# A change to a kernel

A Trainium2 kernel in Tile. Each change is traced through the code before it is run; then its result is given, and at the end why.

## The kernel

This version passes the check below. Parts that the changes do not touch are left out, as marked.

~~~python
from contextlib import ExitStack
import concourse.bass as bass
import concourse.tile as tile
from concourse import mybir
from concourse.masks import make_identity
from concourse._compat import with_exitstack
F32 = mybir.dt.float32
I32 = mybir.dt.int32
SP = mybir.EngineType.SP
PE = mybir.EngineType.PE
ACT = mybir.EngineType.Activation
DVE = mybir.EngineType.DVE
POOL = mybir.EngineType.Pool
AF = mybir.ActivationFunctionType
ALU = mybir.AluOpType
AX = mybir.AxisListType
PSUM = bass.MemoryType.PSUM
DRAM = bass.MemoryType.DRAM
P = 128
LN_EPS = 1e-5
@with_exitstack
def flamingo_gated_layer(
    ctx: ExitStack,
    tc: tile.TileContext,
    x: bass.AP,
    x_t: bass.AP,
    context_t: bass.AP,
    g_xattn: bass.AP,
    g_ffn: bass.AP,
    wq_t: bass.AP,
    wk_t: bass.AP,
    wv: bass.AP,
    gate_w: bass.AP,
    gate_b: bass.AP,
    w1: bass.AP,
    w2: bass.AP,
    w3: bass.AP,
    b_all: bass.AP,
    out: bass.AP,
):
    nc = tc.nc
    B, S, D = x.shape
    E = gate_w.shape[1]
    NT = B * S
    NC = D // P
    G = 512
    NG = NT // G
    TG = G // P
# ... lines 49 to 55 stand in the diff
    K = 2
# ... lines 57 to 65 stand in the diff
    x_f = x.flatten_outer_dims()
    x_ct = x_t.rearrange("(c p) n -> p c n", p=P)
    c_ct = context_t.rearrange("(c p) n -> p c n", p=P)
    o_f = out.flatten_outer_dims()
    const = ctx.enter_context(tc.tile_pool(name="const", bufs=1))
    resid = ctx.enter_context(tc.tile_pool(name="resid", bufs=1))
    stat = ctx.enter_context(tc.tile_pool(name="stat", bufs=3))
    dram = ctx.enter_context(tc.tile_pool(name="dram", bufs=1, space=DRAM))
    xg = [resid.tile([P, TG, D], F32, tag=f"x{g}", name=f"x{g}") for g in range(NG)]
    def load_value(src, low, high, why, behind=None):
        loads, values = nc.values_load_multi_w_load_instructions(
            src, engines=[SP], min_val=low, max_val=high,
            skip_runtime_bounds_check_because=why, bass_reorder=False,
        )
        if behind is not None:
            for ins in loads:
                tc.add_manual_dep(
                    ins.ins, behind.ins.name,
                    mybir.DependencyInfo(
                        mybir.DependencyClass.NoSync, mybir.DependencyReason.DATA
                    ),
                    reason="registers are few",
                )
        return values[0]
    def load_on_all(src, low, high, why):
        _, values = nc.values_load_multi_w_load_instructions(
            src, engines=[PE, DVE, ACT, POOL, SP], min_val=low, max_val=high,
            skip_runtime_bounds_check_because=why, bass_reorder=False,
        )
        return values[0]
    def load_x(g):
        nc.sync.dma_start(
            xg[g], x_f[g * G : (g + 1) * G, :].rearrange("(t p) d -> p t d", p=P)
        )
    ident = const.tile([P, P], F32, name="ident")
    make_identity(nc, ident)
    neg_half = const.tile([P, TG], F32, name="neg_half")
    nc.gpsimd.memset(neg_half, -0.5)
    rank = const.tile([P, 1, E], F32, name="rank")
    for e in range(E):
        nc.gpsimd.memset(rank[:, :, e : e + 1], float(E - e))
    ones = const.tile([P, P], F32, name="ones")
    nc.gpsimd.memset(ones, 1.0)
    before = const.tile([P, P], F32, name="before")
# ... lines 110 to 114 left out
    first = const.tile([P, E], F32, name="first")
    nc.gpsimd.iota(
        first, [[CAP, E]], base=0, channel_multiplier=0, allow_small_or_imprecise_dtypes=True
    )
    nc.vector.tensor_copy(head, first)
    g_raw = const.tile([P, 2], F32, name="g_raw")
    nc.scalar.dma_start(g_raw[:, 0:1], g_xattn.partition_broadcast(P))
    nc.scalar.dma_start(g_raw[:, 1:2], g_ffn.partition_broadcast(P))
    gate = const.tile([P, 2], F32, name="gate")
    nc.scalar.activation(gate, g_raw, AF.Tanh)
    EP = P // TG
    gw = const.tile([P, NC, EP], F32, name="gw")
    nc.gpsimd.memset(gw, 0.0)
    nc.scalar.dma_start(gw[:, :, :E], gate_w.rearrange("(c p) e -> p c e", p=P))
    gb = const.tile([BG * EP, 1], F32, name="gb")
    nc.gpsimd.memset(gb, 0.0)
    for b in range(BG):
        nc.scalar.dma_start(gb[b * EP : b * EP + E, :], gate_b.unsqueeze(1))
    picked = const.tile([P, NTT, EP], F32, name="picked")
    nc.gpsimd.memset(picked, 0.0)
    pickedT = const.tile([P, NG, P], F32, name="pickedT")
    vpart = const.tile([P, NC, NB], F32, name="vpart")
    pairs = const.tile([P, NTT, K, 2], I32, name="pairs")
    nc.gpsimd.iota(
        pairs[:, :, :, 0], [[P, NTT], [0, K]], base=0, channel_multiplier=1,
    )
# ... lines 141 to 146 stand in the diff
            st = stat.tile([P, 6], F32, tag="bn", name="bn")
            nc.vector.bn_stats(st, xg[g][:, t, :])
            nc.vector.bn_aggr(mv[:, t, :], st)
        return mv
    def deviations(mv, tag, times=1.0):
        veps = stat.tile([P, TG], F32, tag="veps", name="veps")
        nc.vector.tensor_scalar(veps, mv[:, :, 1], LN_EPS, times, ALU.add, ALU.mult)
        rstd = stat.tile([P, TG], F32, tag=f"rstd{tag}", name="rstd")
        nc.gpsimd.tensor_tensor(rstd, veps, neg_half, ALU.pow)
        return rstd
    gat = ctx.enter_context(tc.tile_pool(name="gat", bufs=1))
    tabs = ctx.enter_context(tc.tile_pool(name="tabs", bufs=1))
    none = gat.tile([P, ROWS // P, 2], I32, tag="xq", name="none")
    nc.gpsimd.memset(none[:, :, 0], NT)
    nc.gpsimd.memset(none[:, :, 1], 0)
    zeros = gat.tile([1, D], F32, tag="xnT", name="zeros")
    nc.gpsimd.memset(zeros, 0.0)
    def clear_lists():
        nc.sync.dma_start(lists.rearrange("(p r) k -> p r k", p=P), none)
        nc.sync.dma_start(tokens[NT:, :], zeros)
    rows1 = ctx.enter_context(tc.tile_pool(name="rows1", bufs=2))
# ... lines 168 to 174 stand in the diff
            )
            n0 = s.g * G + t * P
            nc.sync.dma_start(tokens[n0 : n0 + P, :], xn)
        s.xq = gat.tile([P, G // SQ, P], F32, tag="xq", name="xq")
        mine = tokens[s.g * G : (s.g + 1) * G, :]
        for q in range(4):
            nc.sync.dma_start(
                s.xq[q * SQ : (q + 1) * SQ],
# ... lines 183 to 189 stand in the diff
            out.rearrange("p c (t b) -> p t c b", b=SQ),
            quarters.rearrange("p t (c a) -> p t c a", a=SQ),
        )
    def logits(s):
        lp = ps_t.tile([P, S], F32, tag="pt", name="pt")
        for c in range(NC):
            for b in range(BG):
                nc.tensor.matmul(
                    lp[b * EP : (b + 1) * EP, :], gw[:, c, :],
                    s.xnT[:, c, b * S : (b + 1) * S],
# ... lines 200 to 207 stand in the diff
        nc.scalar.activation(pr, pr, AF.Exp, bias=nmax, accum_out=tot)
# ... lines 209 to 223 stand in the diff
        )
        shape = [P, TG, E]
        rank_bc = rank.broadcast_to(shape)
        left, s.hots = probs, []
        mine = pairs[:, s.g * TG : (s.g + 1) * TG, :, :].bitcast(F32)
        for i in range(K):
            top = mine[:, :, i, 1:2]
            nc.vector.tensor_reduce(top, left, AX.X, ALU.max)
            key = stat.tile(shape, F32, tag="key", name="key")
            nc.vector.tensor_tensor(key, left, top.broadcast_to(shape), ALU.is_equal)
            nc.vector.tensor_tensor(key, key, rank_bc, ALU.mult)
            best = stat.tile([P, TG, 1], F32, tag="best", name="best")
            nc.vector.tensor_reduce(best, key, AX.X, ALU.max)
            hot = stat.tile(shape, F32, tag=f"hot{i}", name=f"hot{i}")
            nc.vector.tensor_tensor(hot, rank_bc, best.broadcast_to(shape), ALU.is_equal)
            s.hots.append(hot)
            if i + 1 < K:
                left = stat.tile(shape, F32, tag="left", name="left")
# ... lines 242 to 254 stand in the diff
            nc.vector.tensor_tensor(head, cps[:, 1, t, :], head, ALU.add)
        for i in range(K):
            nc.vector.tensor_tensor(s.hots[i], s.hots[i], slot, ALU.mult)
            row = stat.tile([P, TG, 1], F32, tag=f"row{i}", name=f"row{i}")
            nc.vector.tensor_reduce(row, s.hots[i], AX.X, ALU.add)
            idx = stat.tile([P, TG], I32, tag=f"idx{i}", name=f"idx{i}")
            nc.vector.tensor_copy(idx, row.rearrange("p t o -> p (t o)"))
            for t in range(TG):
                at = bass.IndirectOffsetOnAxis(ap=idx[:, t : t + 1], axis=0)
                ins = nc.gpsimd.indirect_dma_start(
# ... lines 265 to 271 stand in the diff
    steps = tabs.tile([P, 1, NS], F32, name="steps")
    nc.gpsimd.iota(
        steps, [[0, 1], [SB, NS]], base=0, channel_multiplier=0,
        allow_small_or_imprecise_dtypes=True,
    )
    number = tabs.tile([P, NB, 1], F32, name="number")
    nc.gpsimd.iota(
        number, [[1, NB], [0, 1]], base=0, channel_multiplier=0,
        allow_small_or_imprecise_dtypes=True,
    )
    own = tabs.tile([P, NB, E], F32, name="own")
    table = tabs.tile([1, 2, NB], I32, name="table")
    def tabulate(begin, b0, n, whole):
        size = tabs.tile([P, E, 1], F32, tag="size", name="size")
        nc.vector.tensor_tensor(size, head.unsqueeze(2), begin.unsqueeze(2), ALU.subtract)
        if whole:
            nc.vector.tensor_scalar(size, size, float(1 - SB), None, ALU.add)
        shape = [P, E, NS]
        more = tabs.tile(shape, F32, tag="more", name="more")
        nc.vector.tensor_tensor(
            more, size.broadcast_to(shape), steps.broadcast_to(shape), ALU.is_gt
        )
        blocks = tabs.tile([P, E, 1], F32, tag="blocks", name="blocks")
        nc.vector.tensor_reduce(blocks, more, AX.X, ALU.add)
        until = tabs.tile([P, E + 1], F32, tag="until", name="until")
        nc.vector.memset(until, 0.0)
        for e in range(E):
            nc.vector.tensor_tensor(
                until[:, e + 1 : e + 2], until[:, e : e + 1], blocks[:, e, :], ALU.add
            )
        past = tabs.tile([P, NB, E + 1], F32, tag="past", name="past")[:, :n, :]
        shape = [P, n, E + 1]
        nc.vector.tensor_tensor(
            past, number[:, :n, :].broadcast_to(shape),
            until.unsqueeze(1).broadcast_to(shape), ALU.is_ge,
        )
        mine = own[:, b0 : b0 + n, :]
        nc.vector.tensor_tensor(mine, past[:, :, :E], past[:, :, 1:], ALU.subtract)
        shape = [P, n, E]
        base = tabs.tile([P, 1, E], F32, tag="base", name="base")
        nc.vector.scalar_tensor_tensor(
            base[:, 0, :], until[:, :E], -float(SB), begin, ALU.mult, ALU.add
        )
        nc.vector.tensor_scalar(base, base, -float(ZROW), None, ALU.add)
        at = tabs.tile([P, NB, E], F32, tag="at", name="at")[:, :n, :]
        nc.vector.scalar_tensor_tensor(
            at, number[:, :n, :].broadcast_to(shape), float(SB), base.broadcast_to(shape),
            ALU.mult, ALU.add,
        )
        nc.vector.tensor_tensor(at, at, mine, ALU.mult)
        place = tabs.tile([P, 2, NB, 1], F32, tag="place", name="place")[:, :, :n, :]
        nc.vector.tensor_reduce(place[:, 0], at, AX.X, ALU.add)
        nc.vector.tensor_scalar(place[:, 0], place[:, 0], float(ZROW), None, ALU.add)
        nc.vector.scalar_tensor_tensor(
            at, rank.broadcast_to(shape), -1.0, mine, ALU.mult, ALU.mult
        )
        nc.vector.tensor_reduce(place[:, 1], at, AX.X, ALU.add)
        nc.vector.tensor_scalar(
            place[:, 1], place[:, 1], float(E), float(E - 1), ALU.add, ALU.min
        )
        nc.vector.tensor_copy(
# ... lines 333 to 353 stand in the diff
        return load_value(
            table[:, 0, b : b + 1], 0, ZROW, "an entry of a list, or ZROW", behind
        )
# ... lines 357 to 420 stand in the diff
            return src.rearrange("(c p) o -> p c o", p=P)
        def projections():
            for c in range(NC):
                nc.sync.dma_start(wq_sb[:, c, :], weight(wq_t)[:, c, :])
                nc.sync.dma_start(wk_sb[:, c, :], weight(wk_t)[:, c, :])
        def inputs(g):
            xT = xTs[g % 2]
            nc.sync.dma_start(xT, x_ct[:, :, g * G : (g + 1) * G])
            ctxT = ctxTs[g % 2]
            nc.sync.dma_start(ctxT, c_ct[:, :, g * G : (g + 1) * G])
            load_x(g)
            return xT, ctxT
        def merge():
            pss = [ps_m.tile([P, D], F32, tag="mm", name="mm") for _ in range(NC)]
            for c in range(NC):
                mean = stat.tile([P, 1], F32, tag="wmean", name="wmean")
                nc.vector.tensor_reduce(mean, wq_sb[:, c, :], AX.X, ALU.add)
                nc.vector.tensor_scalar(mean, mean, 1.0 / D, None, ALU.mult)
                nc.vector.tensor_scalar(
                    wq_sb[:, c, :], wq_sb[:, c, :], mean, None, ALU.subtract
                )
                for dc in range(NC):
                    nc.tensor.matmul(
                        pss[dc], wq_sb[:, c, dc * P : (dc + 1) * P], wk_sb[:, c, :],
                        start=(c == 0), stop=(c == NC - 1),
                    )
            for dc in range(NC):
                nc.scalar.copy(m_sb[:, dc, :], pss[dc])
        exps_out = [
            [dram.tile([S, S], F32, name=f"exps{i}{b}") for b in range(BG)] for i in range(2)
        ]
        class Group:
            pass
        def begin(g):
            s = Group()
            s.g = g
            s.xT, s.ctxT = inputs(g)
            return s
        def scales(s):
            s.scale = deviations(norms(s.g, "a"), "a", float(D))
        def query(s, oc):
            ps = ps_m.tile([P, G], F32, tag="mm", name="mm")
            for c in range(NC):
                nc.tensor.matmul(
                    ps, m_sb[:, c, oc * P : (oc + 1) * P], s.xT[:, c, :],
                    start=(c == 0), stop=(c == NC - 1),
                )
            nc.scalar.copy(qT[:, oc, :], ps)
        def scores(s, b):
            if b == 0:
                s.exps, s.coefs = [], []
            sc = ps_s.tile([P, ST, S], F32, tag="sc", name="sc")
            for t in range(ST):
                q0 = b * S + t * P
                for c in range(NC):
                    nc.tensor.matmul(
                        sc[:, t, :], qT[:, c, q0 : q0 + P],
# ... lines 478 to 483 left out
            own = s.scale[:, b * ST : (b + 1) * ST]
# ... lines 485 to 487 left out
            for t in range(ST):
                nc.scalar.activation(
                    ex[:, t, :].rearrange("p (q k a) -> p k q a", q=4, a=SQ),
                    sc[:, t, :].rearrange("p (k q a) -> p k q a", q=4, a=SQ), AF.Exp,
                    bias=nbias[:, t : t + 1], scale=own[:, t : t + 1],
                    accum_out=tot[:, t : t + 1],
# ... lines 494 to 496 left out
        def weigh(s):
            for b in range(BG):
# ... lines 499 to 501 left out
                nc.vector.tensor_scalar(coef, inv, gate[:, 0:1], None, ALU.mult)
                s.coefs[b] = coef
        def values(s, t):
            if t == 0:
                s.v = acts.tile([P, TG, D], F32, tag="v", name="v")
            ps = ps_m.tile([P, D], F32, tag="mm", name="mm")
            for c in range(NC):
                nc.tensor.matmul(
                    ps, s.ctxT[:, c, t * P : (t + 1) * P], wv_sb[:, c, :],
                    start=(c == 0), stop=(c == NC - 1),
                )
            nc.scalar.copy(s.v[:, t, :], ps)
        def send_exps(s, b):
# ... lines 515 to 518 left out
            eq = work.tile([P, S // SQ, S // 4], F32, tag="eq", name="eq")
            for q in range(4):
                nc.sync.dma_start(
                    eq[q * SQ : (q + 1) * SQ],
                    away[:, q * S // 4 : (q + 1) * S // 4].rearrange("(t p) k -> p t k", p=SQ),
                )
            s.eqs.append(eq)
        def turn_exps(s, b):
            eT = work.tile([P, ST, S], F32, tag="eT", name="eT")
            turn_quarters(eT, s.eqs[b])
            s.eT.append(eT)
        def mix(s):
            s.mv = stat.tile([P, TG, 2], F32, tag="mvb", name="mv")
            for t in range(TG):
                b, own = divmod(t, ST)
                ps = ps_m.tile([P, D], F32, tag="mm", name="mm")
                for k in range(ST):
                    nc.tensor.matmul(
                        ps, s.eT[b][:, k, own * P : (own + 1) * P], s.v[:, b * ST + k, :],
                        start=(k == 0), stop=(k == ST - 1),
                    )
                row = xg[s.g][:, t, :]
                nc.vector.scalar_tensor_tensor(
                    row, ps, s.coefs[b][:, own : own + 1], row, ALU.mult, ALU.add
                )
                st = stat.tile([P, 6], F32, tag="bn", name="bn")
                nc.vector.bn_stats(st, row)
                nc.vector.bn_aggr(s.mv[:, t, :], st)
            s.rstd = deviations(s.mv, "b")
        with tc.manual_schedule(engines={PE, ACT, DVE, SP}):
            projections()
            now = begin(0)
            nc.sync.dma_start(wv_sb, weight(wv))
            clear_lists()
            merge()
            scales(now)
            for oc in range(NC):
                query(now, oc)
            last, who, rows = None, {}, {}
# ... lines 558 to 567 stand in the diff
                send_exps(now, 1)
# ... lines 569 to 586 stand in the diff
                        lists_a.rearrange("(p r) k -> p r k", p=P),
                        lists.rearrange("(p r) k -> p r k", p=P),
                    )
# ... lines 590 to 596 stand in the diff
                normalise(now)
                scales(after)
                turn_rows(now)
                for oc in range(NC):
# ... lines 601 to 702 stand in the diff
            n = 1
            for d in shape:
                n *= d
            names = "abcd"[: len(shape)]
            used[i] += n
            return rooms[i][:, used[i] - n : used[i]].rearrange(
                f"p ({' '.join(names)}) -> p {' '.join(names)}", **dict(zip(names, shape))
            )
        def summed(parts, owners):
            n = parts.shape[2]
            shape = [P, NC, E, n]
            by = top(0, *shape[1:])
            nc.vector.tensor_tensor(
                by, parts.unsqueeze(2).broadcast_to(shape),
                owners.rearrange("p b e -> p e b").unsqueeze(1).broadcast_to(shape), ALU.mult,
            )
            total = top(1, NC, E)
            nc.vector.tensor_reduce(total, by, AX.X, ALU.add)
            return total
        most = summed(vpart[:, :, : NF - 1], own[:, : NF - 1, :])
        rest = summed(vpart[:, :, NF - 1 :], own[:, NF - 1 :, :])
        vT = top(1, NC, TG, EP)
        nc.gpsimd.memset(vT, 0.0)
        shape = [P, NC, TG, E]
        nc.vector.tensor_tensor(
# ... lines 728 to 734 stand in the diff
            )
        v_sb = top(1, D)
# ... lines 737 to 743 stand in the diff
                strip = slice(t * EP, (t + 1) * EP)
                nc.tensor.matmul(
                    ps, pickedT[strip, g, :], v_sb[strip, :], start=True, stop=True
# ... lines 747 to 755 stand in the diff
            queue.dma_start(
                o_f[g * G : (g + 1) * G, :].rearrange("(t p) d -> p t d", p=P), xg[g]
            )
_INS = [
    "x", "x_t", "ctx_t", "g_xattn", "g_ffn", "wq_t", "wk_t", "wv",
    "L0_ffn_gate_w", "L0_ffn_gate_b", "L0_ffn_w1", "L0_ffn_w2", "L0_ffn_w3", "b_all",
]
_OUT = (16, 256, 512)
def kernel(**inputs):
# ... lines 765 to 768 left out
    b_all = _np.stack([_np.asarray(inputs[f"L0_ffn_b{i}"]) for i in (1, 2, 3)], axis=1)
    b_all = b_all.reshape(b_all.shape[0], 3, -1, P).transpose(0, 3, 1, 2)
    inputs["b_all"] = b_all.reshape(b_all.shape[0], P, -1)
# ... lines 772 to 783 left out
    for name in _INS:
        a = _np.ascontiguousarray(inputs[name])
        arrays[f"in_{name}"] = a
        args.append(
            nc.dram_tensor(f"in_{name}", a.shape, mybir.dt.from_np(a.dtype), kind="ExternalInput").ap()
        )
    args.append(nc.dram_tensor("out_0", _OUT, F32, kind="ExternalOutput").ap())
# ... lines 791 to 794 left out
~~~

## The check

Each version is built for the chip and then run in the instruction-level simulator with its race detector on. The run must end, and the outputs must be finite and agree with the reference within bounds. A version can fail by a data race, a semaphore race, a deadlock, NaN or inf, wrong values, a read of memory that it has not written, or a refusal by the build. The simulator fills memory that was never written with NaN and refuses most reads of bytes that still belong to an earlier tile. Tile gives a tile its slot at its first write; tiles of one tag take their slots in the order in which the code first writes them, while other ready work may be reordered; a deadlock over slots is found when the kernel is built.

## Change 1, to the kernel above

~~~diff
--- before.py
+++ after.py
@@ -49,7 +49,8 @@
     BG = G // S
     ST = S // P
     NTT = NT // P
-    SB = 264
+    H = 264
+    SB = 2 * H
     SQ = P // 4
     SBT = -(-SB // SQ)
     SL = SBT * SQ
@@ -57,9 +58,10 @@
     NF = -(-NT * K // SB)
     NB = (NT * K + E * (SB - 1)) // SB
     NS = -(-NT // SB)
-    NA = 6
-    GA = NG - 2
+    NA, GA = 3, NG - 2
+    NM, GM = 5, NG - 1
     assert GA * G * K >= NA * SB + E * (SB - 1)
+    assert GM * G * K >= NM * SB + E * (SB - 1)
     CAP = NT + SB
     ZROW = E * CAP
     ROWS = -(-(ZROW + SL) // P) * P
@@ -141,6 +143,7 @@
     tokens = dram.tile([NT + 1, D], F32, name="tokens")
     lists = dram.tile([ROWS, 2], I32, name="lists")
     lists_a = dram.tile([ROWS, 2], I32, name="lists_a")
+    lists_m = dram.tile([ROWS, 2], I32, name="lists_m")
     def norms(g, tag):
         mv = stat.tile([P, TG, 2], F32, tag=f"mv{tag}", name="mv")
         for t in range(TG):
@@ -168,7 +171,7 @@
     ps_t = ctx.enter_context(tc.tile_pool(name="ps_t", bufs=2, space=PSUM))
     def normalise(s):
         for t in range(TG):
-            xn = gat.tile([P, D], F32, tag="xn", name="xn", bufs=5)
+            xn = gat.tile([P, D], F32, tag="xn", name="xn", bufs=4)
             nc.vector.tensor_scalar(
                 xn, xg[s.g][:, t, :], s.mv[:, t, 0:1], s.rstd[:, t : t + 1],
                 ALU.subtract, ALU.mult,
@@ -183,7 +186,7 @@
                 mine[:, q * P : (q + 1) * P].rearrange("(t p) d -> p t d", p=SQ),
             )
     def turn_rows(s):
-        s.xnT = gat.tile([P, NC, G], F32, tag="xnT", name="xnT")
+        s.xnT = gat.tile([P, NC, SL], F32, tag="xnT", name="xnT")[:, :, :G]
         turn_quarters(s.xnT, s.xq)
     def turn_quarters(out, quarters):
         nc.vector.transpose(
@@ -200,8 +203,10 @@
                     start=(c == 0), stop=(c == NC - 1),
                 )
         n = BG * EP
-        pr = gat.tile([n, S], F32, tag="pr", name="pr")
-        nc.scalar.activation(pr, lp[:n, :], AF.Identity, bias=gb)
+        s.pr = gat.tile([n, S], F32, tag="pr", name="pr")
+        nc.scalar.activation(s.pr, lp[:n, :], AF.Identity, bias=gb)
+    def soften(s):
+        n, pr = BG * EP, s.pr
         nmax = stat.tile([n, 1], F32, tag="gmax", name="gmax")
         nc.vector.tensor_reduce(nmax, pr, AX.X, ALU.max, negate=True)
         tot = stat.tile([n, 1], F32, tag="gtot", name="gtot")
@@ -209,15 +214,16 @@
         inv = stat.tile([n, 1], F32, tag="ginv", name="ginv")
         nc.vector.reciprocal(inv, tot)
         nc.vector.tensor_scalar(pr, pr, inv, None, ALU.mult)
-        s.pr = pr
-    def choose(s):
-        pt = ps_t.tile([P, ST, BG, EP], F32, tag="pt", name="pt")
+    def show_probs(s):
+        pt = s.pt = ps_t.tile([P, ST, BG, EP], F32, tag="pt", name="pt")
         n = BG * EP
         for t in range(ST):
             nc.tensor.transpose(
                 pt[:, t].rearrange("p b e -> p (b e)"), s.pr[:, t * P : (t + 1) * P],
                 ident[:n, :n],
             )
+    def choose(s):
+        pt = s.pt
         probs = stat.tile([P, TG, E], F32, tag="probs", name="probs")
         nc.vector.tensor_copy(
             probs.rearrange("p (b t) e -> p t b e", b=BG), pt[:, :, :, :E]
@@ -242,13 +248,16 @@
                 nc.vector.scalar_tensor_tensor(left, hot, -2.0, probs, ALU.mult, ALU.add)
         both = picked[:, s.g * TG : (s.g + 1) * TG, :E]
         nc.vector.tensor_tensor(both, s.hots[0], s.hots[1], ALU.add)
-    def place(s):
+    def count(s):
         both = picked[:, s.g * TG : (s.g + 1) * TG, :]
-        cps = ps_t.tile([P, 2, TG, E], F32, tag="pt", name="pt")
+        cps = s.cps = ps_t.tile([P, 2, TG, E], F32, tag="pt", name="pt")
         nc.tensor.matmul(cps[:, 0], before, both[:, :, :E], start=True, stop=True)
         nc.tensor.matmul(cps[:, 1], ones, both[:, :, :E], start=True, stop=True)
         tps = ps_t.tile([P, P], F32, tag="pt", name="pt")
         nc.tensor.transpose(tps, both.rearrange("p t e -> p (t e)"), ident)
+        nc.scalar.copy(pickedT[:, s.g, :], tps)
+    def place(s):
+        cps = s.cps
         slot = stat.tile([P, TG, E], F32, tag="slot", name="slot")
         for t in range(TG):
             nc.vector.tensor_tensor(slot[:, t, :], cps[:, 0, t, :], head, ALU.add)
@@ -265,7 +274,6 @@
                     out=lists, out_offset=at, in_=pairs[:, s.g * TG + t, i, :], in_offset=None
                 )
                 apart("lists", ins)
-        nc.scalar.copy(pickedT[:, s.g, :], tps)
     def apart(group, ins):
         tc.declare_no_dep(ins.ins, group=group, reason="the rows are different")
         tc.add_to_no_dep_group(group, ins.ins)
@@ -333,21 +341,29 @@
             table[:, :, b0 : b0 + n], place[:1].rearrange("p k b o -> p k (b o)")
         )
         return until
+    def untaken(n):
+        taken = tabs.tile([P, E, 1], F32, tag="taken", name="taken")
+        nc.vector.tensor_reduce(
+            taken, own[:, :n, :].rearrange("p b e -> p e b"), AX.X, ALU.add
+        )
+        begin = tabs.tile([P, E], F32, tag="begin", name="begin")
+        nc.vector.scalar_tensor_tensor(
+            begin, taken.rearrange("p e o -> p (e o)"), float(SB), first, ALU.mult, ALU.add
+        )
+        return begin
     def tabulate_early():
         tabulate(first, 0, NA, True)
+    def tabulate_more():
+        tabulate(untaken(NA), NA, NM - NA, True)
     def tabulate_rest():
-        taken = tabs.tile([P, E, 1], F32, name="taken")
-        nc.vector.tensor_reduce(
-            taken, own[:, :NA, :].rearrange("p b e -> p e b"), AX.X, ALU.add
-        )
-        begin = tabs.tile([P, E], F32, name="begin")
-        nc.vector.scalar_tensor_tensor(
-            begin, taken.rearrange("p e o -> p (e o)"), float(SB), first, ALU.mult, ALU.add
-        )
-        until = tabulate(begin, NA, NB - NA, False)
+        until = tabulate(untaken(NM), NM, NB - NM, False)
         extra = tabs.tile([1, 1], I32, name="extra")
-        nc.vector.tensor_scalar(extra, until[:1, E:], -float(NF - NA), None, ALU.add)
+        nc.vector.tensor_scalar(extra, until[:1, E:], -float(NF - NM), None, ALU.add)
         return extra
+    def lists_of(b):
+        return lists_a if b < NA else lists_m if b < NM else lists
+    def groups_of(b):
+        return GA if b < NA else GM if b < NM else NG
     issued = []
     def load_start(b):
         behind = issued[-1] if issued else None
@@ -357,64 +373,77 @@
     def load_tokens(b):
         r = load_start(b)
         who = tabs.tile([SQ, SBT, 2], I32, tag="who", name="who", bufs=4)
-        src = lists_a if b < NA else lists
+        src = lists_of(b)
         ins = nc.sync.dma_start(
             who, src[bass.ds(r, SL), :].rearrange("(t p) k -> p t k", p=SQ)
         )
         issued.append(ins)
         return who
+    class Rows:
+        pass
     def gather(b, who):
-        def keep(ins):
-            if b < NA:
-                tc.keep_in_program_order(ins)
-        at = tabs.tile([P, SBT], I32, tag="quarter", name="quarter", bufs=2)
+        r = Rows()
+        r.b, r.next = b, 0
+        r.at = tabs.tile([P, SBT], I32, tag="quarter", name="quarter", bufs=2)
         for q in range(4):
-            keep(nc.gpsimd.tensor_scalar(
-                at[q * SQ : (q + 1) * SQ, :], who[:, :, 0], 4.0, float(q), ALU.mult, ALU.add
+            tc.keep_in_program_order(nc.gpsimd.tensor_scalar(
+                r.at[q * SQ : (q + 1) * SQ, :], who[:, :, 0], 4.0, float(q), ALU.mult, ALU.add
             ))
-        if b < NA:
-            keep(nc.gpsimd.tensor_scalar(at, at, 4.0 * GA * G - 1, None, ALU.min))
-        rows = rows1.tile([P, SBT, P], F32, tag="xr", name="xr")
-        src = (tokens[: GA * G, :] if b < NA else tokens).rearrange("n (q d) -> (n q) d", q=4)
-        for t in range(SBT):
-            keep(nc.gpsimd.indirect_dma_start(
-                out=rows[:, t, :], out_offset=None, in_=src,
-                in_offset=bass.IndirectOffsetOnAxis(ap=at[:, t : t + 1], axis=0),
+        if b < NM:
+            tc.keep_in_program_order(nc.gpsimd.tensor_scalar(
+                r.at, r.at, 4.0 * groups_of(b) * G - 1, None, ALU.min
             ))
-        return rows
-    def turn(rows):
-        xT = rows1.tile([P, NC, SL], F32, tag="xT", name="xT")
-        turn_quarters(xT, rows)
-        return xT
-    def load_expert(b):
+        r.rows = rows1.tile([P, SBT, P], F32, tag="xr", name="xr")
+        return r
+    def fetch(r, until=SBT):
+        src = (tokens[: groups_of(r.b) * G, :] if r.b < NM else tokens).rearrange(
+            "n (q d) -> (n q) d", q=4
+        )
+        for t in range(r.next, until):
+            tc.keep_in_program_order(nc.gpsimd.indirect_dma_start(
+                out=r.rows[:, t, :], out_offset=None, in_=src,
+                in_offset=bass.IndirectOffsetOnAxis(ap=r.at[:, t : t + 1], axis=0),
+            ))
+        r.next = until
+    def turn(xT, r, i):
+        n = NC // 2
+        turn_quarters(
+            xT[:, i * n : (i + 1) * n, :], r.rows[:, :, i * n * SQ : (i + 1) * n * SQ]
+        )
+    class Expert:
+        pass
+    def open_expert(b):
+        x = Expert()
         behind = issued[-1] if issued else None
-        e = load_value(
+        x.e = load_value(
             table[:, 1, b : b + 1], 0, E - 1, "clamped to the last expert", behind
         )
-        ws = []
-        bias = tabs.tile([P, 3 * NC], F32, tag="bias", name="bias", bufs=3)
-        nc.sync.dma_start(bias, b_all[bass.ds(e, 1)].rearrange("o p c -> p (o c)"))
-        for w in (w1, w2, w3):
-            t = wide_tile("w_e")
-            ins = nc.sync.dma_start(
-                t, w[bass.ds(e, 1)].rearrange("o (c p) f -> p (o c) f", p=P)
-            )
-            ws.append(t)
+        x.bias = tabs.tile([P, 3 * NC], F32, tag="bias", name="bias", bufs=3)
+        nc.sync.dma_start(x.bias, b_all[bass.ds(x.e, 1)].rearrange("o p c -> p (o c)"))
+        x.ws, x.sums = [], []
+        return x
+    def load_layer(x):
+        t = raw.tile([P, NC, D], F32, tag="w", name="w_e")
+        w = (w1, w2, w3)[len(x.ws)]
+        ins = nc.sync.dma_start(
+            t, w[bass.ds(x.e, 1)].rearrange("o (c p) f -> p (o c) f", p=P)
+        )
+        x.ws.append(t)
         issued.append(ins)
-        return ws, bias
-    held, weights = {}, {}
-    wide = ctx.enter_context(tc.tile_pool(name="wide", bufs=6))
-    def wide_tile(name):
-        return wide.tile([P, NC, D], F32, tag="wide", name=name)
+    raw = ctx.enter_context(tc.tile_pool(name="raw", bufs=3))
+    weights = {}
+    held = {}
     with (
+        tc.tile_pool(name="wide", bufs=1) as wide,
         tc.tile_pool(name="acts", bufs=1) as acts,
         tc.tile_pool(name="work", bufs=2) as work,
         tc.tile_pool(name="ps_m", bufs=4, space=PSUM) as ps_m,
         tc.tile_pool(name="ps_s", bufs=2, space=PSUM) as ps_s,
     ):
-        xTs, ctxTs = [wide_tile("xT0"), None], [wide_tile("ctxT0"), None]
-        m_sb, xTs[1] = wide_tile("m_sb"), wide_tile("xT1")
-        qT, ctxTs[1] = wide_tile("qT"), wide_tile("ctxT1")
+        wide_sb = [wide.tile([P, NC, D], F32, name=f"wide{i}") for i in range(3)]
+        early = [raw.tile([P, NC, D], F32, tag="w", name=f"early{i}") for i in range(3)]
+        xTs, ctxTs = [early[0], early[1]], [wide_sb[0], wide_sb[1]]
+        qT, m_sb = wide_sb[2], early[2]
         wq_sb, wk_sb = xTs[1], qT
         wv_sb = acts.tile([P, NC, D], F32, name="wv_sb")
         def weight(src):
@@ -558,10 +587,10 @@
             for g in range(NG):
                 after = None
                 if g + 1 == NG:
-                    for b in range(3):
+                    for b in range(NA):
                         who[b] = load_tokens(b)
-                    for b in range(2):
-                        rows[b] = gather(b, who[b])
+                    rows[0] = gather(0, who[0])
+                    fetch(rows[0])
                 scores(now, 0)
                 send_exps(now, 0)
                 scores(now, 1)
@@ -569,18 +598,24 @@
                 if g + 1 < NG:
                     after = begin(g + 1)
                 else:
-                    weights[0] = load_expert(0)
+                    weights[0] = open_expert(0)
+                    load_layer(weights[0])
                 if last:
                     logits(last)
+                    soften(last)
                 weigh(now)
                 values(now, 0)
                 values(now, 1)
                 if last:
+                    show_probs(last)
                     choose(last)
+                if not after:
+                    load_layer(weights[0])
                 turn_exps(now, 0)
                 values(now, 2)
                 turn_exps(now, 1)
                 if last:
+                    count(last)
                     place(last)
                 if g == GA:
                     nc.sync.dma_start(
@@ -590,7 +625,17 @@
                     tabulate_early()
                 values(now, 3)
                 if not after:
-                    held[0] = turn(rows[0])
+                    nc.sync.dma_start(
+                        lists_m.rearrange("(p r) k -> p r k", p=P),
+                        lists.rearrange("(p r) k -> p r k", p=P),
+                    )
+                    tabulate_more()
+                    load_layer(weights[0])
+                    rows[1] = gather(1, who[1])
+                    fetch(rows[1], 4)
+                    held[0] = gat.tile([P, NC, SL], F32, tag="xnT", name="xnT")
+                    for i in range(2):
+                        turn(held[0], rows[0], i)
                 mix(now)
                 if not after:
                     break
@@ -601,102 +646,208 @@
                     query(after, oc)
                 last, now = now, after
     with (
-        tc.tile_pool(name="hid", bufs=1) as hid,
-        tc.tile_pool(name="rows2", bufs=2) as rows2,
-        tc.tile_pool(name="ps_f", bufs=4, space=PSUM) as ps_f,
-        tc.tile_pool(name="ps_x", bufs=2, space=PSUM) as ps_x,
+        tc.tile_pool(name="hid", bufs=3) as hid,
+        tc.tile_pool(name="comb", bufs=1) as comb,
+        tc.tile_pool(name="rows2", bufs=1) as rows2,
+        tc.tile_pool(name="ps_f", bufs=2, space=PSUM) as ps_f,
     ):
+        def hidden(name):
+            return hid.tile([P, NC, SL], F32, tag="h", name=name)
+        def pair(tag):
+            return [ps_f.tile([P, H], F32, tag=tag, name=f"ps_{tag}") for _ in range(2)]
         def load_weights(b):
             r = load_start(b)
             wbc = rows2.tile([P, SB, 2], I32, tag="wbc", name="wbc")
-            src = lists_a if b < NA else lists
             ins = nc.sync.dma_start(
                 wbc.rearrange("p r k -> p (r k)"),
-                src[bass.ds(r, SB), :].rearrange("r k -> (r k)").partition_broadcast(P),
+                lists_of(b)[bass.ds(r, SB), :].rearrange("r k -> (r k)").partition_broadcast(P),
             )
             issued.append(ins)
             return wbc[:, :, 1].bitcast(F32)
-        def layer(w_sb, src, put):
-            for oc in range(NC):
-                ps = ps_f.tile([P, SB], F32, tag="ff", name="ff")
-                for c in range(NC):
-                    nc.tensor.matmul(
-                        ps, w_sb[:, c, oc * P : (oc + 1) * P], src[:, c, :SB],
-                        start=(c == 0), stop=(c == NC - 1),
-                    )
-                put(oc, ps)
-        def experts(b, xT, ws, bias, wbc):
-            h1 = hid.tile([P, NC, SB], F32, tag="h1", name="h1")
-            h2 = hid.tile([P, NC, SB], F32, tag="h2", name="h2")
-            def act(i, oc, dst, ps):
+        def add(out, a, b):
+            nc.vector.tensor_tensor(out, a, b, ALU.add)
+        def sub(out, a, b):
+            nc.vector.tensor_tensor(out, a, b, ALU.subtract)
+        def part(w, i, j):
+            n, d = NC // 2, D // 2
+            return w[:, n * j : n * (j + 1), d * i : d * (i + 1)]
+        def sums(x):
+            w = x.ws[len(x.sums)]
+            s = comb.tile([P, 3, NC // 2, D // 2], F32, tag="s", name="s", bufs=2)
+            s2, s3, s4 = s[:, 0], s[:, 1], s[:, 2]
+            sub(s3, part(w, 0, 0), part(w, 1, 0))
+            add(part(w, 1, 0), part(w, 1, 0), part(w, 1, 1))
+            sub(s2, part(w, 1, 0), part(w, 0, 0))
+            sub(s4, part(w, 0, 1), s2)
+            x.sums.append((part(w, 1, 0), s2, s3, s4))
+        def layer(x, i, src, early=(), late=()):
+            w = x.ws[i]
+            s1, s2, s3, s4 = x.sums[i]
+            def half(a, j):
+                return src[:, 2 * a : 2 * a + 2, j * H : (j + 1) * H]
+            t1, t2, t3, t4 = (
+                comb.tile([P, 2, H], F32, tag=f"t{n}", name=f"t{n}") for n in range(4)
+            )
+            u2, u3 = (comb.tile([P, 2, H], F32, tag=f"u{n}", name=f"u{n}") for n in range(2))
+            sub(t1, half(0, 1), half(0, 0))
+            sub(t2, half(1, 1), t1)
+            sub(t3, half(1, 1), half(0, 1))
+            sub(t4, half(1, 0), t2)
+            for work in early:
+                work()
+            dst = hidden("h")
+            def product(ps, a, b, first):
+                for o in range(2):
+                    for k in range(2):
+                        nc.tensor.matmul(
+                            ps[o], a[:, k, o * P : (o + 1) * P], b[:, k, :],
+                            start=(first and k == 0), stop=(k == 1),
+                            skip_group_check=True,
+                        )
+            def out(a, j, o):
+                return dst[:, 2 * a + o, j * H : (j + 1) * H]
+            def put(a, j, o, ps):
+                c = i * NC + 2 * a + o
                 nc.scalar.activation(
-                    dst, ps, AF.Relu, bias=bias[:, i * NC + oc : i * NC + oc + 1]
-                )
-            def put3(oc, ps):
-                y = rows2.tile([P, SB], F32, tag="y", name="y", bufs=3)
-                act(2, oc, y, ps)
-                wy = rows2.tile([P, SB], F32, tag="wy", name="wy", bufs=2)
-                nc.vector.scalar_tensor_tensor(
-                    wy, y, 1.0, wbc, ALU.mult, ALU.mult, accum_out=vpart[:, oc, b : b + 1],
-                )
-            layer(ws[0], xT, lambda oc, ps: act(0, oc, h1[:, oc, :], ps))
+                    out(a, j, o), ps, AF.Relu, bias=x.bias[:, c : c + 1]
+                )
+            ps_x, ps_w, ps_z = pair("x"), pair("w"), pair("z")
+            product(ps_x, part(w, 0, 0), half(0, 0), True)
+            for o in range(2):
+                nc.scalar.copy(ps_w[o], ps_x[o])
+            product(ps_z, s1, t1, True)
+            product(ps_x, s2, t2, False)
+            for o in range(2):
+                nc.scalar.copy(u2[:, o, :], ps_x[o])
+            product(ps_w, part(w, 0, 1), half(1, 0), False)
+            for o in range(2):
+                put(0, 0, o, ps_w[o])
+            ps_y = pair("w")
+            for o in range(2):
+                add(ps_y[o], ps_z[o], u2[:, o, :])
+            product(ps_x, s3, t3, False)
+            for o in range(2):
+                nc.scalar.copy(u3[:, o, :], ps_x[o])
+                add(out(1, 1, o), ps_z[o], u3[:, o, :])
+                put(1, 1, o, out(1, 1, o))
+            product(ps_y, s4, half(1, 1), False)
+            for o in range(2):
+                put(0, 1, o, ps_y[o])
+            for work in late:
+                work()
+            product(ps_x, part(w, 1, 1), t4, False)
+            for o in range(2):
+                put(1, 0, o, ps_x[o])
+            return dst
+        pending = []
+        def flush(n):
+            for work in pending[:n]:
+                work()
+            del pending[:n]
+        def value(b, oc, y, wbc):
+            row = y[:, oc, :SB]
+            nc.vector.scalar_tensor_tensor(
+                row, row, 1.0, wbc, ALU.mult, ALU.mult, accum_out=vpart[:, oc, b : b + 1]
+            )
+        def one(b, after, extra={}):
+            x = weights[b]
+            if len(x.ws) < 3:
+                load_layer(x)
+            if b + 2 < after and b + 2 in who:
+                rows[b + 2] = gather(b + 2, who[b + 2])
+                fetch(rows[b + 2])
+            h = layer(
+                x, 0, held[b],
+                [lambda: flush(2), lambda: sums(x)] + extra.get("early0", []),
+                [lambda: flush(2)] + extra.get("late0", []),
+            )
             yield
-            layer(ws[1], h1, lambda oc, ps: act(1, oc, h2[:, oc, :], ps))
-            yield
-            layer(ws[2], h2, put3)
-        def one(b, after):
             wbc = load_weights(b)
-            if b + 2 < after:
-                rows[b + 2] = gather(b + 2, who[b + 2])
             if b + 1 < after:
-                weights[b + 1] = load_expert(b + 1)
-            if b + 3 < after:
-                who[b + 3] = load_tokens(b + 3)
-            layers = experts(b, held[b], *weights[b], wbc)
-            next(layers)
-            yield
-            next(layers)
+                weights[b + 1] = open_expert(b + 1)
+                load_layer(weights[b + 1])
+            h = layer(
+                x, 1, h, [lambda: sums(x)] + extra.get("early1", []), extra.get("late1", [])
+            )
             yield
             if b + 1 < after:
-                held[b + 1] = turn(rows[b + 1])
-            for _ in layers:
-                pass
+                load_layer(weights[b + 1])
+            if b + 3 < after and b + 3 not in (NM, NM + 1):
+                who[b + 3] = load_tokens(b + 3)
+            if b + 1 < after:
+                held[b + 1] = hidden("xT")
+                h = layer(
+                    x, 2, h,
+                    [
+                        lambda: turn(held[b + 1], rows[b + 1], 0),
+                        lambda: sums(weights[b + 1]),
+                    ],
+                    [lambda: turn(held[b + 1], rows[b + 1], 1)],
+                )
+            else:
+                h = layer(x, 2, h)
+            for oc in range(NC):
+                pending.append(lambda oc=oc: value(b, oc, h, wbc))
         def run(steps):
             for _ in steps:
                 pass
-        with tc.manual_schedule(engines={PE, ACT, DVE, SP}):
+        ORDER = {PE, ACT, DVE, SP}
+        with tc.manual_schedule(engines=ORDER):
+            fetch(rows[1])
+            for ps in pair("w"):
+                nc.tensor.matmul(ps, ident, held[0][:, 0, :H], start=True, stop=True)
+            sums(weights[0])
             nc.vector.memset(vpart[:, :, NF:], 0.0)
-            block = one(0, NF + 1)
+            run(one(0, NF, {
+                "late0": [lambda: normalise(now)], "late1": [lambda: turn_rows(now)],
+            }))
+            logits(now)
+            block = one(1, NF, {
+                "early0": [lambda: soften(now)], "early1": [lambda: choose(now)],
+            })
             next(block)
-            normalise(now)
+            show_probs(now)
+            run(block)
+            block = one(2, NF, {"early1": [lambda: place(now)]})
             next(block)
+            count(now)
             run(block)
-            turn_rows(now)
-            block = one(1, NF + 1)
+            extra = []
+            block = one(3, NF, {"early1": [lambda: extra.append(tabulate_rest())]})
             next(block)
-            logits(now)
             next(block)
-            choose(now)
+            for b in range(NM, NM + 2):
+                who[b] = load_tokens(b)
+            rows[NM] = gather(NM, who[NM])
+            fetch(rows[NM])
             run(block)
-            place(now)
-            extra = tabulate_rest()
-        with tc.manual_schedule(engines={PE}):
-            for b in range(2, NA):
-                run(one(b, NF + 1))
-        count = load_on_all(extra, 0, NB - NF, "blocks beyond those of any routing")
-        with tc.manual_schedule(engines={PE}):
-            for b in range(NA, NF):
-                run(one(b, NF + 1))
-        for n in tc.Switch(count, NB - NF + 1):
+            for b in range(4, NM):
+                run(one(b, NF))
+        extras = load_on_all(extra[0], 0, NB - NF, "blocks beyond those of any routing")
+        with tc.manual_schedule(engines=ORDER):
+            for b in range(NM, NF):
+                run(one(b, NF))
+            flush(NC)
+        for n in tc.Switch(extras, NB - NF + 1):
             issued.clear()
-            with tc.manual_schedule(engines={PE}):
-                if n > 1:
-                    who[NF + 1] = load_tokens(NF + 1)
-                    rows[NF + 1] = gather(NF + 1, who[NF + 1])
-                if n > 2:
-                    who[NF + 2] = load_tokens(NF + 2)
+            with tc.manual_schedule(engines=ORDER):
+                ahead = range(NF, min(NF + 3, NF + n))
+                for b in ahead:
+                    who[b] = load_tokens(b)
+                for b in ahead[:2]:
+                    rows[b] = gather(b, who[b])
+                    fetch(rows[b])
+                for b in ahead[:1]:
+                    weights[b] = open_expert(b)
+                    load_layer(weights[b])
+                    load_layer(weights[b])
+                    sums(weights[b])
+                    held[b] = hidden("xT")
+                    for i in range(2):
+                        turn(held[b], rows[b], i)
                 for b in range(NF, NF + n):
                     run(one(b, NF + n))
+                flush(NC)
         rooms = [gat.tile([P, NC * D], F32, tag=tag, name="room") for tag in ("xq", "xnT")]
         used = [0, 0]
         def top(i, *shape):
@@ -728,7 +879,7 @@
             vT[:, :, :, :E], most.unsqueeze(2).broadcast_to(shape),
             rest.unsqueeze(2).broadcast_to(shape), ALU.add,
         )
-        vps = ps_x.tile([P, D], F32, tag="px", name="px")
+        vps = ps_t.tile([P, D], F32, tag="pt", name="vps")
         for c in range(NC):
             nc.tensor.transpose(
                 vps[:, c * P : (c + 1) * P], vT[:, c].rearrange("p t e -> p (t e)"), ident
@@ -737,7 +888,7 @@
         nc.vector.tensor_scalar(v_sb, vps, gate[:, 1:2], None, ALU.mult)
         for g in range(NG):
             for t in range(TG):
-                pool, tag = ((ps_f, "ff"), (ps_x, "px"), (ps_f, "ff"), (ps_t, "pt"))[t]
+                pool, tag = ((ps_f, "x"), (ps_f, "z"), (ps_f, "w"), (ps_t, "pt"))[t]
                 ps = pool.tile(
                     [P, D], F32, tag=tag, name="out_ps"
                 )
@@ -747,9 +898,9 @@
                 )
                 row = xg[g][:, t, :]
                 if t == TG - 1:
-                    add = rows2.tile([P, D], F32, tag="add", name="add", bufs=2)
-                    nc.scalar.copy(add, ps)
-                    nc.gpsimd.tensor_tensor(row, row, add, ALU.add)
+                    more = hid.tile([P, D], F32, tag="h", name="more")
+                    nc.scalar.copy(more, ps)
+                    nc.gpsimd.tensor_tensor(row, row, more, ALU.add)
                 else:
                     nc.vector.tensor_tensor(row, ps, row, ALU.add)
             queue = nc.scalar if g % 2 else nc.sync
~~~

### Trace

1. Hunks in order.
 - Constants: SB 264→528 with H=264. NA=3/GA, NM=5/GM. lists_m added.
 - gat: xn bufs 5→4; xnT widened to SL and sliced.
 - Router: logits, soften, show_probs, choose, count and place are split. Tag pt is held across the splits.
 - untaken and tabulate_more are added. Gather and fetch are split; tag xr has bufs 2.
 - Experts: open_expert and load_layer, on pool raw (3 slots).
 - Phase one: xTs and m_sb in raw, ctxTs and qT in wide.
 - Phase two: hid (3), comb, rows2 (1), ps_f tags x, w, z (2 each). The layer becomes a 2x2 fast product.
 - Tail: vps in pt, out_ps in x, z, w, pt, and `more` in hid.

2. Constants. The output is 16×256×512, so NT=4096, NG=8, NC=4, SQ=32. SBT=17, SL=544, NF=16. E is not printed. With E=8 the asserts read 6144≥1584+4216=5800 and 7168≥2640+4216=6856, and NB=23. Both hold.

3. Is the block product right? With A the transposed weight, `part(w, i, j)` is A[i][j] (output i, contraction j), and `half(a, j)` is B[a][j].
 - sums: s3=A11−A21 is taken before A21 is overwritten by s1=A21+A22. Then s2=s1−A11 and s4=A12−s2.
 - t1=B12−B11, t2=B22−t1, t3=B22−B12, and t4=B21−t2, the negative of the usual term.
 - ps_x runs A11B11, then +s2t2 (u2), then +s3t3 (u3), then +A22·t4, which gives C21. C11 = copy of A11B11 + A12B21. C12 = s1t1+u2+s4B22. C22 = s1t1+u3.
 All four match the Winograd identity, and `out(a, j, o)` puts them at row block a and column half j. A21 is never used raw afterwards.

4. PSUM written bits. `nc.scalar.copy(ps_w[o], ps_x[o])` seeds a bank, and a matmul with start=False must add to it. The Trainium skill's PSUM page says ScalarE and VectorE writes leave the bits alone, and a matmul without first_mm adds only where a bit is set. Who sets them? `for ps in pair("w"): nc.tensor.matmul(ps, ident, held[0][:, 0, :H], start=True...)` writes both w slots, columns 0 to 263, all partitions. Tag w has exactly two slots, each its own bank. Until out_ps at the tail no start=True reaches tag w, so the bits stay set through ps_w and ps_y of every layer and Switch branch. x and z open with start=True. That closes it.

5. PSUM space and operands. ps_t has 2 banks and ps_f 3×2, so 8. Phase one: 2+4+2=8. ps_y takes the w slots after put(0,0) has read ps_w; its first write follows on DVE, so no cycle. `add(ps_y[o], ps_z[o], u2...)` has one PSUM input. All writes are fp32, and N=264 fits a bank.

6. raw slots. early holds xT0, xT1 (also wq) and m_sb. At g=7, query(7) ran at the end of g=6, so the last readers of all three stand earlier in PE order; the three load_layer calls for expert 0 find slots. In steady state, w[b+1][0] is loaded after layer 0 of b has read w[b][0], [1] after layer 1, and [2] at the start of one(b+1). sums always takes a matrix loaded in an earlier stage. Tag s has 2: the current layer's and the next's.

7. hid slots. Block 0: h1 in A, h2 in B, xT1 in C, h3 in A again. Block 1, layer 0: h3 pending (A), xT1 (C), h1' (B). Three are live, which is the limit. Both flush(2) calls free A before layer 1 asks for h2', and C frees with layer 0. Layer 2 then has h2', xT2 and h3', also three. Does anything read columns 528 to 543, never written in h? half ends at 2H=528, and value uses :SB. No.

8. wbc with one buffer: load_weights(b) stands after layer 0 of b, and the values of b−1 were flushed inside that layer. The last ones go by `flush(NC)`, and each Switch branch drains its own. The lambda takes oc as a default; h is final when it runs.

9. Rows and lists. lists_a is copied at g=6 after place(5), six groups; lists_m at g=7 after place(6), seven. tabulate_more runs after that place, on whole blocks from untaken(3). Rows 3 and 4 read lists_m and tokens[:3584], clamped; only columns beyond 528 can hold clamped rows. who[3] and who[4] come from one(0) and one(1). who[5] and who[6] are skipped there and loaded in block 3 after tabulate_rest, and group 7's tokens (late0 of block 0) and lists (block 2) precede it. rows[5] is gathered while rows[4] holds the other slot, rows[3] having been turned in block 2. rows[6] comes in one(4), after rows[4] was turned. Tile orders the copy of lists against scatters, as the no-dependence group holds only scatters.

10. xnT has one slot. s.xnT of group 6 is last read in logits(last). held[0] then takes it, written over all 544 columns by two turns, and is read by the seeding matmuls and layer 0. turn_rows(now) is in late1, layer 1. No cycle.

11. pt has two slots: lp is released by the Identity activation, pt by choose, tps by pickedT's copy, cps by place. At count the earlier two are free. In phase two show_probs precedes choose, and count precedes place.

12. Space. Phase two adds hid 26112, comb 12288+8448+4224, rows2 4224: 55296 bytes. Leaving phase one are wide 24576, wv_sb and v 16384, and work: eq and eT 8192, plus ex, whose line is left out. raw and wide together equal the old six slots; rows1 and tabs shrink, and xn drops 2048. The old phase one held 65536+49152+18432+27648+24576=185344 without ex; the new phase two holds 65536+24576+17408+26112+55296=188928. The 3584 difference is covered by ex at two buffers (4096) if it lies in work, or partly by the smaller tables. No refusal follows from the printed lines.

13. Registers: x.e lives over up to four DMAs, with each load queued behind issued[-1]; few overlap. In the Switch, n=0 leaves ahead empty; n≥1 loads two layers, and one() loads the third. The rooms still hold the smaller summed tables (480 and 256 elements).

14. Weighing: no certain fault was met. The riskiest new access is the accumulation onto ScalarE and VectorE data in tag w, closed by the `pair("w")` seeding matmuls. What remains is the unprinted SBUF total and rounding in the fast product, both in fp32. The forecast is that the version passes.

Verdict before the run: it passes the check (chance of passing: 80 in 100).

### Result

The version passed the check. It also gave the right result on a Trainium2 chip.

## Why change 1 passed

A near version deadlocked:

~~~text
DeadlockException: Deadlock detected!
Tile s_7428 (needed by I-7429, InstTensorTensor from kernel.py::670) is waiting for a slot of tag 's' (without tag= or offset=, a tile's tag is its name) of pool 'comb' (bufs=2); all of that tag's slots are held by s_7269, s_7353.
If the tiles on a line above must be live at the same time, raise bufs= for their tag or give some of them another tag.
  line 935, in kernel: with _tile.TileContext(nc) as tc:
~~~

From that version to this one (the hunks that bear on the fault; 4 others are left out):

~~~diff
--- before.py
+++ after.py
@@ -822,21 +823,27 @@
             run(block)
             for b in range(4, NM):
-                run(one(b, NF + 1))
+                run(one(b, NF))
         extras = load_on_all(extra[0], 0, NB - NF, "blocks beyond those of any routing")
         with tc.manual_schedule(engines=ORDER):
             for b in range(NM, NF):
-                run(one(b, NF + 1))
+                run(one(b, NF))
             flush(NC)
-        begun = weights[NF].ws, weights[NF].sums
         for n in tc.Switch(extras, NB - NF + 1):
             issued.clear()
-            weights[NF].ws, weights[NF].sums = list(begun[0]), list(begun[1])
             with tc.manual_schedule(engines=ORDER):
-                if n > 1:
-                    who[NF + 1] = load_tokens(NF + 1)
-                    rows[NF + 1] = gather(NF + 1, who[NF + 1])
-                    fetch(rows[NF + 1])
-                if n > 2:
-                    who[NF + 2] = load_tokens(NF + 2)
+                ahead = range(NF, min(NF + 3, NF + n))
+                for b in ahead:
+                    who[b] = load_tokens(b)
+                for b in ahead[:2]:
+                    rows[b] = gather(b, who[b])
+                    fetch(rows[b])
+                for b in ahead[:1]:
+                    weights[b] = open_expert(b)
+                    load_layer(weights[b])
+                    load_layer(weights[b])
+                    sums(weights[b])
+                    held[b] = hidden("xT")
+                    for i in range(2):
+                        turn(held[b], rows[b], i)
                 for b in range(NF, NF + n):
                     run(one(b, NF + n))
~~~

The tightest place is tag `s` of pool `comb`, `bufs=2`: the current layer's sums and the next layer's. That is enough if a tile's last reader precedes the request for the second tile after it.

In the near version `one(b, NF + 1)` made the first sums of `weights[NF]` before the Switch, and each branch restored them by `list(begun[1])`. Every branch with n ≥ 1 therefore read one tile, and it stayed held through the whole Switch. A branch's layer 0 took the second slot for layer 1; layer 1's early `sums(x)` then asked for a third. The message fits this: `s_7428` waits while `s_7269` and `s_7353` hold both slots. Likely these are layer 2's sums, the carried tile and layer 1's sums in the first branch that runs a block.

Here `one(b, NF)` carries nothing across, and each branch runs its own `sums(weights[b])`, so every `s` tile that a branch reads is made and last read inside that branch. The rule, that a slot is freed only after all of a tile's readers in code order, branches included, agrees with the message and the code.

The accumulation onto copied data holds because `pair("w")` matmuls with `start=True` set the written bits first; the Trainium skill's PSUM page says that a later matmul without `first_mm` adds where the bit is set.

The trace in hindsight. The forecast was right. Step 4 settled the main hazard on the chip, the written bits under tag `w`; it holds. The place where the near version broke was only half checked: step 6 counted "Tag s has 2: the current layer's and the next's" for the steady state, and step 13 visited the Switch without asking which `s` tiles cross it.

Step 6 is false in "sums always takes a matrix loaded in an earlier stage": in a Switch branch `sums(weights[b])` follows two `load_layer(weights[b])` calls directly; this is harmless.

Step 13's "each load queued behind issued[-1]" does not hold for the first load of a Switch branch, since `issued.clear()` leaves it nothing to queue behind.

Step 2 used E=8 and step 13 used sizes built on it; E is not printed. Step 12 leaned on the left-out `ex` and pool; the result settles that the build finds space, and that the registers suffice.

To carry over. When tiles are made before a Switch and read in its branches, count their slots as held until the Switch ends, and check that the tag's `bufs` still covers what one branch keeps live.
